# A change to a kernel

A Trainium2 kernel in raw Bass. Each change is traced through the code before it is run; then its result is given, and at the end why.

## The inputs

From the reference program:

~~~python
kernel_name = 'mk_decoder_preln_d1_seqx_r8_b0f0e4'
~~~

The reference program's inputs, by name, type and shape:

~~~text
x: float32 [64, 64, 128]
ctx_1024: float32 [64, 64, 128]
L0_attn_Wv: float32 [128, 128]
L0_attn_bv: float32 [128]
L0_attn_Wo: float32 [128, 128]
L0_attn_bo: float32 [128]
L0_ffn_router_w: float32 [7, 128]
L0_ffn_routing_bias: float32 [7]
L0_ffn_sw1: float32 [352, 128]
L0_ffn_sw2: float32 [128, 352]
L0_ffn_sw3: float32 [352, 128]
L0_ffn_ew1: float32 [7, 352, 128]
L0_ffn_ew2: float32 [7, 128, 352]
L0_ffn_ew3: float32 [7, 352, 128]
~~~

## The kernel

This version passes the check below. Parts that the changes do not touch are left out, as marked.

~~~python
from contextlib import ExitStack
import concourse.bass as bass
from concourse import mybir
P = 128
D = 128
S = 64
B = 64
H = 16
DK = D // H
NB = P // S
U = B // NB
G = 2
HG = H // G
HP = H // 2
E = 7
NE = E + 1
I = 352
NTOK = B * S
CH = 3
LAST = I - (CH - 1) * P
SLOTS = (NTOK + E * (P - 1)) // P
NROW = 4
HALF = D + 2
# ... lines 24 to 26 left out
END = 4
# ... lines 28 to 30 left out
RING = 8
CHUNK = 4
FIRST = U - END
VW = 2 * 2 * DK
K_DIRECT = 1
NOWHERE = 1.0e6
EPS = 1e-5
# ... lines 38 to 43 left out
AX = mybir.AxisListType
def build(nc, x, ctxk, ctxv, wv, bv, wo, bo, rw, rb, wup, wdn, ident, hmask, tri, small, tokens, out):
    ctx = ExitStack()
    with ctx:
        def sb(name, shape, dt=F32):
            return ctx.enter_context(nc.sbuf_tensor(name, shape, dt))
        sems = {}
        def sem(name):
            if name not in sems:
                sems[name] = ctx.enter_context(nc.semaphore(name))
            return sems[name]
        ring = sb("ring", [P, RING * (NB * HG * S + 2 * 2 * P)])
        kx = ring[:, 0:RING * NB * HG * S].rearrange("p (u b h k) -> p u b h k", u=RING, b=NB, h=HG)
        vx = ring[:, RING * NB * HG * S:].rearrange("p (u c) -> p u c", u=RING)
        hs_all = ring[:, 0:SLOTS * ROW].rearrange("p (s c) -> p s c", s=SLOTS)
        rows_all = sb("rows_all", [P, U, ROW])
        h_all = rows_all[:, :, 0:D]
        meta = rows_all[:, :, WT:HALF]
        x_all = rows_all[:, :, HALF:HALF + D]
# ... lines 63 to 65 left out
        early_y = [spare[:, 380 + 2 * CH * P + D * i:380 + 2 * CH * P + D * (i + 1)] for i in range(EARLY)]
        hT_all = sb("hT_all", [P, U, D])
        wup_sb = sb("wup_sb", [P, NE, 2 * I])
# ... lines 69 to 78 stand in the diff
        obias = sb("obias", [P, D])
        rb_sb = sb("rb_sb", [P, E])
        id_sb = sb("id_sb", [P, P])
# ... lines 82 to 89 left out
        mhalf = sb("mhalf", [P, 2])
# ... lines 91 to 93 left out
        mv = [sb(f"mv{i}", [P, 3, 2]) for i in range(2)]
        ve = sb("ve", [P, 3])
        rs = [sb(f"rs{i}", [P, 3]) for i in range(2)]
        nmean = [sb(f"nmean{i}", [P, 3]) for i in range(2)]
        NORM = {"s": 0, "p": 1, "x": 2}
        xn = {k: sb(f"xn_{k}", [P, D]) for k in "ps"}
        xnT = sb("xnT", [P, D])
        pT = sb("pT", [P, P])
        qT = sb("qT", [P, P])
        k_s = sb("k_s", [P, NB, HG, S])
        v_s = [sb(f"v_s{i}", [P, 2 * 2 * P]) for i in range(2)]
        mx = {k: sb(f"mx_{k}", [P, G, HG]) for k in "sx"}
        pr = {k: sb(f"pr_{k}", [P, G, HG, S]) for k in "sx"}
        prT = {k: sb(f"prT_{k}", [P, G, 4, P]) for k in "sx"}
        oT = {k: sb(f"oT_{k}", [P, G, P]) for k in "sx"}
        rden = {k: sb(f"rden_{k}", [P, HP, 2]) for k in "sx"}
# ... lines 110 to 115 stand in the diff
        ps_o = {"s": bank[4], "x": bank[5]}
        ps_wT = {k: ps_o[k][:, 0:G * P].rearrange("p (g q) -> p g q", g=G) for k in "sx"}
        ps_w = {k: ps_o[k][:, G * P:] for k in "sx"}
# ... lines 119 to 124 stand in the diff
        place_x = sb("place_x", [P, U - LATE], I32)
        token = [sb(f"token{i}", [P, 1], I32) for i in range(NROW)]
        routed_rows = sb("routed_rows", [P, END, D])
# ... lines 128 to 136 left out
        rt = {n: sb(f"rt_{n}", [P, U, E]) for n in ("l", "cl", "q", "pr", "t", "ml", "key", "eq", "oh")}
# ... lines 138 to 144 left out
        load = lambda eng, dst, src, name: eng.dma_start(dst, src).then_inc(sem(name), 16)
# ... lines 146 to 150 left out
        def at(unit):
            return unit + 1
        def steps(eng, body, n, head, tail, turn=2):
# ... lines 154 to 160 left out
        LAG = {"norm": 0, "xT": 0, "proj": 1, "S_s": 1, "soft_s": 2, "out": 3, "xb": 3, "q": 4, "pv_x": 5, "on_x": 6, "st_x": 7}
        LAST_LAG = max(LAG.values())
        px_turn = lambda t: t + 1
# ... lines 164 to 169 stand in the diff
                body(t, u, lambda k: 0 <= u[k] < U)
        def wait_apart(eng, *waits):
# ... lines 172 to 193 left out
        def _(sp):
# ... lines 195 to 197 left out
            load(sp, bv_sb[:], bv.rearrange("(p o) -> p o", o=1), "l_first")
            load(sp, hmask_sb[:], hmask, "l_first")
            load(sp, bvall_sb[:], bv.partition_broadcast(P), "l_bv")
# ... lines 201 to 207 stand in the diff
                place = slice(CHUNK * (c % 2), CHUNK * (c % 2 + 1))
                for g in range(G):
# ... lines 210 to 219 left out
            def cross_values(u):
                if u >= RING:
                    sp.wait_ge(sem("x_pv"), G * (u - RING + 1))
# ... lines 223 to 226 left out
            def keys(c, q, half):
                if c < 2 and q == 0 and half == 0:
                    sp.wait_ge(sem(f"kx_zero{c}"), 2 - c)
                if c >= 2 and q == 0 and half == 0:
                    sp.wait_ge(sem("x_sc"), CHUNK * (c - 1))
                if c >= K_DIRECT and q == 0 and half == 0:
# ... lines 233 to 239 stand in the diff
                             on["s"][S * b:S * (b + 1), :, :, :].rearrange("p a c d -> p (a c) d"), "s_out")
                if 0 <= t - 3 < U:
# ... lines 242 to 248 stand in the diff
                    load(sp, orow[u["out"] % 2][:], o_rows[u["out"], :, :], f"w_rows{u['out'] % 2}")
                for q, half in key_parts(t):
                    keys(t // CHUNK, q, half)
                if t == CHUNK - 1:
# ... lines 253 to 258 stand in the diff
                    load(sp, small_sb[:], small.partition_broadcast(P), "l_router")
                if t == U - 2:
                    load(sp, tok_sb[:], tokens, "l_router")
# ... lines 262 to 264 left out
            def prefill_of_step(t):
                first, last = [min(max(s - 6, 0), U - 6) + min(max(s - 14, 0), SLOTS - U + 6) for s in (t, t + 1)]
# ... lines 267 to 299 left out
                sp.wait_ge(sem("e_done"), k + 1)
                load(sp, out_units[:, FIRST + k, :], x_all[:, FIRST + k, :], "e_out")
            sp.wait_ge(sem("e_out"), 16 * END)
        N_FIRST, N_SECOND, N_ROUTER = 16 * 4, 16 * 3, 16 * 4
        V_UNIT = 16 * 2
# ... lines 305 to 308 left out
        def _(pool):
            nc.gpsimd.memset(mhalf[:], -0.5).then_inc(sem("ready"), 1)
            nc.gpsimd.memset(zero[:], 0.0).then_inc(sem("zeroed"), 1)
            for i in range(2):
                nc.gpsimd.memset(mv[i][:], 1.0).then_inc(sem("mv_set"), 1)
            nc.gpsimd.memset(nowhere_row[:, 0:TOK], 0.0).then_inc(sem("nowhere"), 1)
# ... lines 315 to 320 stand in the diff
                nc.gpsimd.memset(v_s[i][:], 0.0).then_inc(sem("v_zero"), 1)
            pool.wait_ge(sem("v_zero"), 2)
            for i in range(2):
                for h2 in range(2):
                    nc.gpsimd.memset(sums_of(v_s[i], h2), 1.0).then_inc(sem("v_ones"), 1)
            pool.wait_ge(sem("v_ones"), 4)
            pool.wait_ge(sem("ready"), 1)
            def normed(k, t, u, dst, free):
                i = t % 2
                if free is not None and u >= 1:
                    pool.wait_ge(sem(free), u)
                nc.gpsimd.tensor_scalar(dst, x_all[:, u, :], nmean[i][:, NORM[k]:NORM[k] + 1], rs[i][:, NORM[k]:NORM[k] + 1],
                                        ALU.add, ALU.mult).then_inc(sem(f"{k}_xn"), 1)
            def body(t, u, live):
# ... lines 335 to 337 left out
                    pool.wait_ge(sem("s_mv"), at(u["q"]))
                    if u["q"] >= 1:
                        pool.wait_ge(sem("s_qT"), u["q"])
                    nc.gpsimd.tensor_scalar(xn["s"][:], x_all[:, u["q"], :], mv[i][:, 0, 0:1], None,
                                            ALU.subtract).then_inc(sem("s_xn"), 1)
# ... lines 343 to 346 left out
                        pool.wait_ge(sem("x_mv"), at(u["st_x"]))
                    nc.gpsimd.tensor_scalar(ve[:, 1:3], mv[i][:, 1:3, 1], EPS, None, ALU.add).then_inc(sem("px_ve"), 1)
                    if u["norm"] >= 2:
                        pool.wait_ge(sem("p_xn"), min(u["norm"] - 1, U))
                    if u["st_x"] >= 2:
                        pool.wait_ge(sem("x_xn"), u["st_x"] - 1)
                    nc.gpsimd.tensor_scalar(nmean[i][:, 1:3], mv[i][:, 1:3, 0], -1.0, None, ALU.mult).then_inc(sem("px_mean"), 1)
                if live("xb"):
                    if u["xb"] == 0:
                        pool.wait_ge(sem("obias"), 1)
                    pool.wait_ge(sem("p_xn"), at(u["xb"]))
                    nc.gpsimd.tensor_tensor(x_all[:, u["xb"], :], x_all[:, u["xb"], :], obias[:], ALU.add).then_inc(sem("p_xb"), 1)
                if live("q"):
                    pool.wait_ge(sem("s_mv"), at(u["q"]))
                    if u["q"] >= 1:
                        pool.wait_ge(sem("s_rs"), u["q"])
                    nc.gpsimd.tensor_scalar(ve[:, 0:1], mv[i][:, 0, 1:2], EPS, float(DK), ALU.add, ALU.mult).then_inc(sem("s_ve"), 1)
                if live("norm") or live("st_x"):
                    pool.wait_ge(sem("px_ve"), px_turn(t))
                    nc.gpsimd.tensor_tensor(rs[i][:, 1:3], ve[:, 1:3], mhalf[:], ALU.pow).then_inc(sem("px_rs"), 1)
                if t == 1:
                    pool.wait_ge(sem("px_rs"), px_turn(t))
                    pool.wait_ge(sem("px_mean"), px_turn(t))
                    normed("p", t, u["norm"], xn["p"][:], "p_xT")
                if live("proj"):
                    pool.wait_ge(sem("p_pT"), at(u["proj"]))
                    if u["proj"] >= 1:
                        pool.wait_ge(sem("s_sc"), u["proj"])
# ... lines 375 to 378 left out
                    pool.wait_ge(sem("px_rs"), px_turn(t))
                    pool.wait_ge(sem("px_mean"), px_turn(t))
                if live("norm") and t != 1:
                    normed("p", t, u["norm"], xn["p"][:], "p_xT")
                if live("on_x"):
                    pool.wait_ge(sem("x_on"), at(u["on_x"]))
                    nc.gpsimd.tensor_tensor(x_all[:, u["on_x"], :], x_all[:, u["on_x"], :],
                                            on["x"][:].rearrange("p a c d -> p (a c d)"), ALU.add).then_inc(sem("x_x"), 1)
                if live("q"):
                    if u["q"] >= 2:
                        pool.wait_ge(sem("x_exp"), G * (u["q"] - 1))
                    pool.wait_ge(sem("s_ve"), at(u["q"]))
                    nc.gpsimd.tensor_tensor(rs[i][:, 0:1], ve[:, 0:1], mhalf[:, 0:1], ALU.pow).then_inc(sem("s_rs"), 1)
                if live("st_x"):
                    normed("x", t, u["st_x"], h_all[:, u["st_x"], :], None)
# ... lines 394 to 400 stand in the diff
                pool.wait_ge(sem("up_out"), at(n))
                nc.gpsimd.tensor_tensor(g, g, early_up[n % 2], ALU.mult).then_inc(sem("early_g"), 1)
            pool.wait_ge(sem("x_xn"), U)
# ... lines 404 to 453 left out
        def _(pe):
            def keep_clock(n, into):
                for _ in range(n):
                    nc.tensor.matmul(into[:, 0:2 * P], nowhere_row[:, 0:P], nowhere_row[:, 0:2 * P], start=True, stop=True)
# ... lines 458 to 461 left out
            def scores(k, u, q, keys):
                if u >= 1:
                    pe.wait_ge(sem(f"{k}_prT"), G * u)
                for g, b in ((0, 0), (1, 1), (0, 1), (1, 0)):
                    last = nc.tensor.matmul(ps_s[k][g][S * b:S * (b + 1), :], q[S * g:S * (g + 1), S * b:S * (b + 1)],
                                            keys[S * g:S * (g + 1), b, :, :].rearrange("p h k -> p (h k)"),
                                            start=True, stop=True)
                last.then_inc(sem(f"{k}_sc"), 1)
            def turn(k, u, g):
                pe.wait_ge(sem(f"{k}_exp"), G * u + g + 1)
                for i in range(4):
                    last = nc.tensor.transpose(ps_s[k][g][:, i * P:(i + 1) * P],
                                               pr[k][:, g, 2 * i:2 * i + 2, :].rearrange("p h k -> p (h k)"), id_sb[:])
                last.then_inc(sem(f"{k}_turn"), 1)
            def weigh(k, u, g, values):
                pe.wait_ge(sem(f"{k}_prT"), G * u + g + 1)
                if g == 0 and u >= 1:
                    pe.wait_ge(sem(f"{k}_on"), u)
                for b in range(NB):
                    for i in range(4):
                        pair = NB * (4 * g + i) + b
                        last = nc.tensor.matmul(ps_wT[k][VW * i:VW * (i + 1), g, S * b:S * (b + 1)],
                                                values[:, VW * pair:VW * (pair + 1)],
                                                prT[k][:, g, i, S * b:S * (b + 1)], start=True, stop=True,
                                                tile_position=(0, VW * i))
                last.then_inc(sem(f"{k}_pv"), 1)
            def turn_back(k, u):
                pe.wait_ge(sem(f"{k}_oe"), at(u))
                for g in range(G):
# ... lines 491 to 506 stand in the diff
            def cross_scores(u):
                if u % CHUNK == 0:
                    pe.wait_ge(sem(f"l_kx{u // CHUNK % 2}"), keys_landed(u // CHUNK))
                pe.wait_ge(sem("x_q"), at(u))
                scores("x", u, qT, kx[:, u % RING, :, :, :])
            def cross_weighed(u):
                pe.wait_ge(sem(f"l_vx{u % RING}"), V_UNIT * (u // RING + 1))
                weigh("x", u, 0, vx[:, u % RING, :])
                weigh("x", u, 1, vx[:, u % RING, :])
            def turn_output(u):
                pe.wait_ge(sem(f"w_rows{u % 2}"), 16 * (u // 2 + 1))
                if u == 0:
                    pe.wait_ge(sem("obias"), 1)
                if u >= 1:
                    pe.wait_ge(sem("x_q"), u)
                nc.tensor.transpose(ps_oT, orow[u % 2][:], id_sb[:]).then_inc(sem("s_oT"), 1)
            def project(u):
                pe.wait_ge(sem("s_onT"), at(u))
                nc.tensor.matmul(ps_wo, onT[:], wo_sb[:], start=True, stop=True).then_inc(sem("s_wo"), 1)
            def body(t, u, live):
# ... lines 527 to 530 left out
                if live("proj"):
                    pe.wait_ge(sem("p_xnT"), at(u["proj"]))
                    for b in range(NB):
                        for j in range(4):
                            h2, k = j // 2, S * b + VW * (j % 2)
                            last = nc.tensor.matmul(
                                ps_v[VW * j:VW * (j + 1), S * b:S * (b + 1)], xnT[:, k:k + VW],
                                wv_sb[:].rearrange("p (a c d) -> p c a d", a=HP, c=2)[:, h2, :, :], start=True, stop=True,
                                tile_position=(0, VW * j))
                    last.then_inc(sem("p_pv"), 1)
                    for j in range(4):
                        rows = slice(VW * j, VW * (j + 1))
                        last = nc.tensor.matmul(ps_pT[rows, :], wv_sb[:, rows], xnT[:], start=True, stop=True, tile_position=(0, VW * j))
# ... lines 544 to 550 stand in the diff
                if live("on_x"):
                    turn_back("x", u["on_x"])
                if live("q"):
# ... lines 554 to 559 left out
                if live("soft_s"):
                    pe.wait_ge(sem("p_v"), at(u["soft_s"]))
                    weigh("s", u["soft_s"], 0, v_s[u["soft_s"] % 2][:])
                    weigh("s", u["soft_s"], 1, v_s[u["soft_s"] % 2][:])
                if live("xT"):
                    pe.wait_ge(sem("p_xn"), at(u["xT"]))
                    if u["xT"] >= 1:
                        pe.wait_ge(sem("p_v"), u["xT"])
                        pe.wait_ge(sem("p_pT"), u["xT"])
# ... lines 569 to 574 stand in the diff
                    project(u["out"])
                if t == 1:
                    keep_clock(3, bank[3])
                if live("S_s"):
# ... lines 579 to 634 stand in the diff
            pe.wait_ge(sem("r_hTall"), len(HT_BATCHES))
            def up(n, p, weights, tokens):
                for ps, first, done in ((ps_gate, 0, "f_gate"), (ps_up, I, "f_up")):
                    for c in range(CH):
                        start = first + min(c * P, I - P)
                        last = nc.tensor.matmul(ps[p][:, c * P:(c + 1) * P], weights[:, start:start + P], tokens,
                                                start=True, stop=True)
                    last.then_inc(sem(done), 1)
# ... lines 643 to 718 left out
        def _(act):
# ... lines 720 to 725 left out
            def exp(k, t, u, g):
                act.wait_ge(sem(f"{k}_sub"), G * u + g + 1)
                if k == "x":
                    act.wait_ge(sem("s_rs"), at(u))
                nc.scalar.activation(pr[k][:, g, :, :], pr[k][:, g, :, :], ACT.Exp,
                                     scale=rs[t % 2][:, 0:1] if k == "x" else float(DK) ** -0.5).then_inc(sem(f"{k}_exp"), 1)
            def turned(k, u, g):
                act.wait_ge(sem(f"{k}_turn"), G * u + g + 1)
                if u >= 1:
                    act.wait_ge(sem(f"{k}_pv"), G * (u - 1) + g + 1)
                nc.scalar.copy(prT[k][:, g, :, :].rearrange("p i q -> p (i q)"), ps_s[k][g]).then_inc(sem(f"{k}_prT"), 1)
            def evicted(k, u):
                act.wait_ge(sem(f"{k}_pv"), G * at(u))
                if u >= 1:
                    act.wait_ge(sem(f"{k}_ot"), u)
                nc.scalar.copy(oT[k][:], ps_wT[k]).then_inc(sem(f"{k}_oe"), 1)
            def bulk_of_step(t):
# ... lines 743 to 748 left out
                if t in k_steps:
                    c, b, half = k_steps.index(t) // 4 + 1, k_steps.index(t) // 2 % 2, k_steps.index(t) % 2
                    units = slice(RING * c + CHUNK * half, RING * c + CHUNK * (half + 1))
                    load(act, kpack[:, units, b, :], ctxk[S * b:S * (b + 1), units, :], f"k_packed{c}")
                if t in (24, 25):
                    half = slice(I * (t - 24), I * (t - 23))
                    load(act, wup_sb[:, E, half], wup[:, E, half], "l_shared")
                if t in (26, 27, 28):
                    down_weights(act, t - 26, slice(E, NE), "l_shared")
            def turned_rows(n):
# ... lines 759 to 765 stand in the diff
                    act.wait_ge(sem("x_sc"), u)
                nc.scalar.copy(qT[:], ps_qT).then_inc(sem("x_q"), 1)
            def output(u):
                act.wait_ge(sem("s_oT"), at(u))
                if u >= 1:
                    act.wait_ge(sem("s_wo"), u)
                nc.scalar.copy(onT[:], ps_oT).then_inc(sem("s_onT"), 1)
            def body(t, u, live):
# ... lines 774 to 783 left out
                        act.wait_ge(sem("s_sc"), u["proj"])
                    nc.scalar.activation(pT[:], ps_pT, ACT.Identity, bias=bv_sb[:, 0:1]).then_inc(sem("p_pT"), 1)
# ... lines 786 to 790 left out
                        act.wait_ge(sem("s_pv"), G * (u["proj"] - 1))
# ... lines 792 to 795 left out
                    last.then_inc(sem("p_v"), 1)
# ... lines 797 to 808 left out
                if live("xT"):
# ... lines 810 to 813 left out
                    nc.scalar.copy(xnT[:], ps_xT).then_inc(sem("p_xnT"), 1)
                if t == 1:
                    act.wait_ge(sem("vx_zero"), 1)
                    for h2 in range(2):
                        ones = sums_of(vx[:, :, :].rearrange("p u c -> p (u c)"), h2)
                        nc.scalar.activation(ones, zero[S * h2:S * (h2 + 1), 0:1].unsqueeze(2).broadcast_to(list(ones.shape)),
                                             ACT.Exp).then_inc(sem("vx_ready"), 1)
                if t == 2:
                    nc.scalar.copy(kx_second, zero[:, 0:1].broadcast_to([P, CHUNK * NB * HG * S])).then_inc(sem("kx_zero1"), 1)
# ... lines 823 to 851 stand in the diff
                if not early_unit(n):
                    act.wait_ge(sem("f_down"), at(n) - 2)
# ... lines 854 to 856 left out
            nc.scalar.activation(rt["q"][:], rt["cl"][:], ACT.Exp, scale=-1.0).then_inc(sem("exped"), 1)
            def up_out(n, p):
# ... lines 859 to 861 left out
                nc.scalar.copy(early_up[p], ps_up[p][:, 0:CH * P]).then_inc(sem("up_out"), 1)
# ... lines 863 to 905 left out
        def _(dve):
            done = [0]
            def link(ins):
                done[0] += 1
                ins.then_inc(sem("chain"), 1)
                dve.wait_ge(sem("chain"), done[0])
            nc.vector.memset(kx[:, 0:CHUNK // 2, :, :, :], 0.0).then_inc(sem("kx_zero0"), 1)
            def moments(k, u):
                if u >= 1:
                    dve.wait_ge(sem(f"{k}_mv"), u)
                nc.vector.bn_stats(st[k][:], x_all[:, u, :]).then_inc(sem(f"{k}_st"), 1)
            def mean_variance(k, t, u):
                dve.wait_ge(sem(f"{k}_st"), at(u))
                dve.wait_ge(sem("mv_set"), 2)
                if k == "s" and u >= 2:
                    dve.wait_ge(sem("s_ve"), u - 1)
                    dve.wait_ge(sem("s_xn"), u - 1)
                if k != "s" and t >= 2:
                    dve.wait_ge(sem("px_ve"), px_turn(t - 2))
                    dve.wait_ge(sem("px_mean"), px_turn(t - 2))
                nc.vector.bn_aggr(mv[t % 2][:, NORM[k], :], st[k][:]).then_inc(sem(f"{k}_mv"), 1)
            def scores_of(k, g):
                return ps_s[k][g].rearrange("p (h k) -> p h k", h=HG)
            both = lambda k: (psum[:, 0:2, :] if k == "s" else psum[:, 2:4, :]).rearrange("p g (h k) -> p g h k", h=HG)
            def maxima(k, u):
                dve.wait_ge(sem(f"{k}_sc"), at(u))
                nc.vector.tensor_reduce(mx[k][:], both(k), AX.X, ALU.max).then_inc(sem(f"{k}_mx"), G)
            def soften_both(k, u):
                dve.wait_ge(sem(f"{k}_mx"), G * at(u))
                if u >= 1:
                    dve.wait_ge(sem(f"{k}_turn"), G * u)
                nc.vector.tensor_tensor(pr[k][:], both(k), mx[k][:].unsqueeze(3).broadcast_to([P, G, HG, S]),
                                        ALU.subtract).then_inc(sem(f"{k}_sub"), G)
            def soften(k, u, g):
                dve.wait_ge(sem(f"{k}_mx"), G * u + g + 1)
                if u >= 1:
                    dve.wait_ge(sem(f"{k}_turn"), G * (u - 1) + g + 1)
                nc.vector.tensor_tensor(pr[k][:, g, :, :], scores_of(k, g), mx[k][:, g, :].unsqueeze(2).broadcast_to([P, HG, S]),
                                        ALU.subtract).then_inc(sem(f"{k}_sub"), 1)
            weighed = lambda k: ps_w[k].rearrange("p (a s c d) -> p a s c d", a=HP, s=2, c=2)
            def invert(k, u):
                dve.wait_ge(sem(f"{k}_ot"), at(u))
                nc.vector.reciprocal(rden[k][:], weighed(k)[:, :, 1, :, 0]).then_inc(sem(f"{k}_rden"), 1)
            def normalise(k, u):
                dve.wait_ge(sem(f"{k}_rden"), at(u))
                if k == "s" and u >= 1:
                    dve.wait_ge(sem("s_out"), 16 * NB * u)
                if k == "x" and u >= 1:
                    dve.wait_ge(sem("x_x"), u)
                nc.vector.tensor_tensor(on[k][:], weighed(k)[:, :, 0, :, :], rden[k][:].unsqueeze(3).broadcast_to([P, HP, 2, DK]),
                                        ALU.mult).then_inc(sem(f"{k}_on"), 1)
            X_LOADS = {0: ("l_x0", 16), 2: ("l_x1", 16), 4: ("l_x4", 16), **{n: (f"l_x{n}", 16 if n == RING else 32) for n in range(RING, U, 4)}}
            def body(t, u, live):
                if live("st_x"):
                    dve.wait_ge(sem("x_x"), at(u["st_x"]))
# ... lines 961 to 969 left out
                    dve.wait_ge(sem("p_xb"), at(u["q"]))
                    dve.wait_ge(sem("s_wo"), at(u["q"]))
# ... lines 972 to 975 left out
                    dve.wait_ge(sem("s_x"), at(u["q"]))
# ... lines 977 to 988 left out
                if live("q"):
                    maxima("x", u["q"])
                    soften_both("x", u["q"])
                if t == 1:
# ... lines 993 to 1010 stand in the diff
                g = gT[p][:].rearrange("p c q -> p (c q)")
                nc.vector.tensor_tensor(g, g, ps_up[p][:, 0:CH * P], ALU.mult).then_inc(sem("f_g"), 1)
            def shared_row(n, p):
                early = isinstance(n, int) and n < EARLY
                dve.wait_ge(sem("y_out" if early else "f_down"), at(n))
                nc.vector.scalar_tensor_tensor(
                    x_all[:, n, :], early_y[n] if early else ps_y[p], r1["c1"][:, n:n + 1] if isinstance(n, int) else r1["c1"][:, bass.ds(n, 1)],
                    x_all[:, n, :], ALU.mult, ALU.add).then_inc(sem("f_y"), 1)
            def b_step(n, k):
                gated(n + 1, (k + 1) % 2)
                if not first_unit(n):
# ... lines 1022 to 1030 stand in the diff
            nc.vector.tensor_scalar(rt["ml"][:], rt["cl"][:], KNEE, None, ALU.min)
            link(nc.vector.tensor_scalar(rt["t"][:], rt["q"][:], Q_KNEE, Q_KNEE, ALU.min, ALU.subtract))
            link(nc.vector.scalar_tensor_tensor(rt["key"][:], rt["t"][:], -8.0, rt["ml"][:], ALU.mult, ALU.add))
# ... lines 1034 to 1037 left out
            nc.vector.tensor_tensor(rt["oh"][:], rt["t"][:], bce(r1["win"][:, :]), ALU.is_equal).then_inc(sem("chosen"), 1)
            dve.wait_ge(sem("chosen"), 1)
            weights = [
                lambda: nc.vector.tensor_tensor(rt["pr"][:], rt["q"][:], rt["oh"][:], ALU.mult),
# ... lines 1042 to 1061 left out
                lambda: nc.vector.tensor_reduce(r1["pos"][:], et["pos"][:].rearrange("p e u -> p u e"), AX.X, ALU.add)]
            nc.vector.tensor_copy(meta[:, :, 1], tok_sb[:])
            AHEAD = 5
# ... lines 1065 to 1071 stand in the diff
                    places[k]().then_inc(sem("place_steps"), 1)
                if k + AHEAD < len(weights):
# ... lines 1074 to 1079 left out
            nc.vector.tensor_scalar(place_h[:], r1["pos"][:, LATE:U], 2.0, None, ALU.mult).then_inc(sem("placed"), 1)
            nc.vector.tensor_scalar(place_x[:], r1["pos"][:, LATE:U], 2.0, 1.0, ALU.mult, ALU.add).then_inc(sem("placed"), 1)
# ... lines 1082 to 1141 left out
            def end_row(k, done):
                dve.wait_ge(sem("f_down"), at(SLOTS + FIRST + k))
# ... lines 1144 to 1163 stand in the diff
    import numpy as np
    import concourse.bacc as bacc
# ... lines 1166 to 1193 left out
~~~

## The check

Each version is built for the chip and then run in the instruction-level simulator with its race detector on. The run must end, and the outputs must be finite and agree with the reference within bounds. A version can fail by a data race, a semaphore race, a deadlock, NaN or inf, wrong values, a read of memory that it has not written, or a refusal by the build. The simulator fills memory that was never written with NaN and refuses most reads of bytes that still belong to an earlier tile. The race detector takes semaphore waits and drains, with what follows from them, as order. Queue order serves between TensorE's matmuls and transposes, except in the row-tile case below; on another engine it does not order a compute instruction's write after an earlier compute instruction's read, whatever the distance. It also counts as data races, when nothing orders them, two engines on one PSUM bank and 32-partition quadrant, reads included; two matmuls from different row tiles of one tiling mode into one bank and quadrant; and two Pool instructions in which different Q7 cores both read or both write the same 16 partitions, the cores being counted from each operand's start partition. A wait on an engine's compute instruction covers its earlier compute instructions. Most reads of SBUF or PSUM bytes last written under another tensor's name are refused, padding included.

## Change 1, to the kernel above

~~~diff
--- before.py
+++ after.py
@@ -69,10 +69,12 @@
         wdn_sb = sb("wdn_sb", [P, NE, CH, D])
         wv_sb = sb("wv_sb", [P, D])
         wo_sb = sb("wo_sb", [P, D])
-        rw_sb = sb("rw_sb", [P, E])
+        rw_sb = sb("rw_sb", [P, VW])
         bv_sb = sb("bv_sb", [P, 1])
         bvall_sb = sb("bvall_sb", [P, D])
         dmask = sb("dmask", [P, DK])
+        gmask = sb("gmask", [P, P // H])
+        wo_turn = sb("wo_turn", [P, DK, D])
         bvh = sb("bvh", [P, H])
         bvrows_sb = sb("bvrows_sb", [P, P])
         bo_sb = sb("bo_sb", [P, D])
@@ -110,6 +112,14 @@
         on = {k: sb(f"on_{k}", [P, HP, 2, DK]) for k in "sx"}
         orow = [sb(f"orow{i}", [P, D]) for i in range(2)]
         onT = sb("onT", [P, D])
+        spread = k_s[:].rearrange("p b h k -> p (b h k)").rearrange("p (d m) -> p d m", d=DK)
+        half_spread = lambda b, n: spread[S * b:S * (b + 1), 4 * n:4 * (n + 1), S * b:S * (b + 1)].rearrange(
+            "p d (h q) -> p d h q", h=H)
+        half_source = lambda b, n: on["s"][S * b:S * (b + 1), :, :, 4 * n:4 * (n + 1)].rearrange(
+            "p a c d -> p d (a c)").unsqueeze(3).broadcast_to([S, 4, H, 4])
+        half_mask = lambda b: gmask[S * b:S * (b + 1), 4 * b:4 * (b + 1)].unsqueeze(1).unsqueeze(1).broadcast_to([S, 4, H, 4])
+        lgT = v_s[0]
+        ve_last, rs_last = sb("ve_last", [P, 1]), sb("rs_last", [P, 1])
         psum = ctx.enter_context(nc.psum_tensor("psum", [P, 8, 512], F32))
         bank = [psum[:, i, :] for i in range(8)]
         ps_s = {"s": [bank[0], bank[1]], "x": [bank[2], bank[3]]}
@@ -119,6 +129,10 @@
         ps_xT = ps_pT = bank[6][:, 0:P]
         ps_v = bank[6][:, P:2 * P]
         ps_qT = ps_oT = ps_wo = ps_bias = bank[7][:, 0:P]
+        ps_last = bank[4][:, 0:P]
+        ps_lgT = bank[7]
+        ps_lg = bank[5].rearrange("p (i j c) -> p j i c", i=4, j=4)
+        hT_bank = [bank[0], bank[6], bank[4], bank[6], bank[2], bank[3], bank[0], bank[2], bank[3], bank[2]]
         ps_r = bank[6][:, 512 - U * E:].rearrange("p (u e) -> p u e", e=E)
         place = sb("place", [P, U], I32)
         place_h = sb("place_h", [P, U - LATE], I32)
@@ -164,6 +178,7 @@
         HT_BATCHES = [range(4 * n, 4 * n + 4) for n in range(7)] + [range(28, 30), range(30, 31), range(31, 32)]
         FIRST_HT = 33
         LAST_FULL = U + LAG["soft_s"]
+        TILED = 16
         def phase_a(body, first=0, last=U + LAST_LAG):
             for t in range(first, last):
                 u = {k: t - d for k, d in LAG.items()}
@@ -201,7 +216,7 @@
             load(sp, x_all[:, 2:4, :], xv[:, 2:4, :], "l_x1")
             load(sp, bo_sb[:], bo.partition_broadcast(P), "l_second")
             load(sp, wo_sb[:], wo, "l_second")
-            load(sp, rw_sb[:], rw, "l_second")
+            load(sp, rw_sb[:, 0:E], rw, "l_second")
             load(sp, x_all[:, 4:RING, :], xv[:, 4:RING, :], "l_x4")
             def cross_keys(c, heads):
                 units = slice(CHUNK * c, CHUNK * (c + 1))
@@ -233,7 +248,7 @@
                     sp.wait_ge(sem(f"k_packed{c // 2}"), 16 * NB * (1 if c == 1 else 2))
                 cross_keys(c, (2 * q + half,))
             def body(t, u, live):
-                if live("out"):
+                if live("out") and u["out"] < U - 1:
                     sp.wait_ge(sem("s_on"), at(u["out"]))
                     for b in range(NB):
                         load(sp, o_dram[u["out"], b, :, :, :].rearrange("h q d -> q h d"),
@@ -242,7 +257,7 @@
                     if t == 3:
                         sp.wait_ge(sem("vx_ready"), 2)
                     cross_values(t - 3)
-                if live("out"):
+                if live("out") and u["out"] < U - 1:
                     sp.wait_ge(sem("s_out"), 16 * NB * at(u["out"]))
                     if u["out"] >= 2:
                         sp.wait_ge(sem("s_oT"), at(u["out"]) - 2)
@@ -253,6 +268,8 @@
                     load(sp, x_all[:, RING:RING + 4, :], xv[:, RING:RING + 4, :], f"l_x{RING}")
                 for tile in prefill_of_step(t):
                     load(sp, hs_tiles[:, tile, 0:HALF], nowhere_row[:, 0:HALF], "prefilled")
+                if 16 <= t < 16 + P // H:
+                    load(sp, wo_turn[H * (t - 16):H * (t - 15), :, :], wo.rearrange("(q d) e -> q d e", d=DK), "l_turn")
                 if t == U - 4:
                     load(sp, rb_sb[:], rb.partition_broadcast(P), "l_router")
                 if t == U - 3:
@@ -315,6 +332,7 @@
             nc.gpsimd.memset(nowhere_row[:, HALF:ROW], 0.0).then_inc(sem("nowhere"), 1)
             nc.gpsimd.memset(nowhere_row[:, TOK:HALF], NOWHERE).then_inc(sem("nowhere"), 1)
             nc.gpsimd.memset(et["pad"][:], 0.0).then_inc(sem("pad_zero"), 1)
+            nc.gpsimd.memset(rw_sb[:, E:VW], 0.0).then_inc(sem("pad_zero"), 1)
             nc.gpsimd.memset(rows_all[:, :, HALF + D:ROW], 0.0).then_inc(sem("row_ends"), 1)
             pool.wait_ge(sem("row_ends"), 1)
             for i in range(2):
@@ -394,7 +412,56 @@
                 if t == 2:
                     nc.gpsimd.memset(wdn_sb[0:P - LAST, :, CH - 1, :], 0.0).then_inc(sem("overlap_zero"), 1)
                     pool.wait_ge(sem("overlap_zero"), 1)
-            phase_a(body)
+            phase_a(body, last=LAST_FULL)
+            def root_s(t, u):
+                i = t % 2
+                pool.wait_ge(sem("s_mv"), at(u))
+                pool.wait_ge(sem("s_rs"), u)
+                nc.gpsimd.tensor_scalar(ve[:, 0:1], mv[i][:, 0, 1:2], EPS, float(DK), ALU.add, ALU.mult).then_inc(sem("s_ve"), 1)
+                pool.wait_ge(sem("x_exp"), G * (u - 1))
+                pool.wait_ge(sem("s_ve"), at(u))
+                nc.gpsimd.tensor_tensor(rs[i][:, 0:1], ve[:, 0:1], mhalf[:, 0:1], ALU.pow).then_inc(sem("s_rs"), 1)
+            def add_x(u):
+                pool.wait_ge(sem("x_on"), at(u))
+                nc.gpsimd.tensor_tensor(x_all[:, u, :], x_all[:, u, :],
+                                        on["x"][:].rearrange("p a c d -> p (a c d)"), ALU.add).then_inc(sem("x_x"), 1)
+            def finish_x(t, u):
+                i = t % 2
+                pool.wait_ge(sem("x_mv"), at(u))
+                nc.gpsimd.tensor_scalar(ve[:, 1:3], mv[i][:, 1:3, 1], EPS, None, ALU.add).then_inc(sem("px_ve"), 1)
+                pool.wait_ge(sem("p_xn"), U)
+                pool.wait_ge(sem("x_xn"), u - 1)
+                nc.gpsimd.tensor_scalar(nmean[i][:, 1:3], mv[i][:, 1:3, 0], -1.0, None, ALU.mult).then_inc(sem("px_mean"), 1)
+                pool.wait_ge(sem("px_ve"), px_turn(t))
+                nc.gpsimd.tensor_tensor(rs[i][:, 1:3], ve[:, 1:3], mhalf[:], ALU.pow).then_inc(sem("px_rs"), 1)
+                pool.wait_ge(sem("px_rs"), px_turn(t))
+                pool.wait_ge(sem("px_mean"), px_turn(t))
+                normed("x", t, u, h_all[:, u, :], None)
+            pool.wait_ge(sem("p_xn"), U)
+            nc.gpsimd.tensor_tensor(x_all[:, U - 1, :], x_all[:, U - 1, :], obias[:], ALU.add).then_inc(sem("p_xb"), 1)
+            pool.wait_ge(sem("s_sc"), U)
+            nc.gpsimd.memset(spread, 0.0).then_inc(sem("pad_zero"), 1)
+            pool.wait_ge(sem("s_on"), U)
+            pool.wait_ge(sem("prepared"), 2)
+            pool.wait_ge(sem("pad_zero"), 3)
+            for n in range(2):
+                nc.gpsimd.tensor_tensor(half_spread(1, n), half_source(1, n), half_mask(1), ALU.mult).then_inc(sem(f"z_spread{n}"), 1)
+            for n in range(2):
+                pool.wait_ge(sem(f"z_spread{n}"), 2)
+            pool.wait_ge(sem("s_mv"), U - 1)
+            pool.wait_ge(sem("s_qT"), U - 2)
+            nc.gpsimd.tensor_scalar(xn["s"][:], x_all[:, U - 2, :], mv[0][:, 0, 0:1], None, ALU.subtract).then_inc(sem("s_xn"), 1)
+            add_x(U - 4)
+            root_s(34, U - 2)
+            finish_x(34, U - 5)
+            root_s(35, U - 1)
+            finish_x(35, U - 4)
+            add_x(U - 3)
+            finish_x(36, U - 3)
+            add_x(U - 2)
+            finish_x(37, U - 2)
+            pool.wait_ge(sem("z_ve"), 1)
+            nc.gpsimd.tensor_tensor(rs_last[:], ve_last[:], mhalf[:, 0:1], ALU.pow).then_inc(sem("z_rs"), 1)
             for n in range(EARLY):
                 g = gT[n % 2][:].rearrange("p c q -> p (c q)")
                 pool.wait_ge(sem("f_act"), at(n))
@@ -491,16 +558,29 @@
                     last = nc.tensor.transpose(ps_w[k][:, P * g:P * (g + 1)], oT[k][:, g, :], id_sb[:])
                 last.then_inc(sem(f"{k}_ot"), 1)
             def turn_rows(n):
-                if n >= 2:
-                    pe.wait_ge(sem("r_hTall"), n - 1)
                 pe.wait_ge(sem("x_xn"), HT_BATCHES[n][-1] + 1)
                 for k, unit in enumerate(HT_BATCHES[n]):
-                    last = nc.tensor.transpose(bank[n % 2][:, P * k:P * (k + 1)], h_all[:, unit, :], id_sb[:])
+                    last = nc.tensor.transpose(hT_bank[n][:, P * k:P * (k + 1)], h_all[:, unit, :], id_sb[:])
                 last.then_inc(sem("r_hT"), 1)
-            def route(n, half=None):
+            def route_tiled():
+                pe.wait_ge(sem("r_hTall"), 4)
+                pe.wait_ge(sem("pad_zero"), 2)
+                pe.wait_ge(sem("x_q"), U)
+                for j in range(4):
+                    last = nc.tensor.matmul(ps_lgT[VW * j:VW * (j + 1), :], rw_sb[:],
+                                            hT_all[:, 4 * j:4 * (j + 1), :].rearrange("p u d -> p (u d)"),
+                                            start=True, stop=True, tile_position=(0, VW * j))
+                last.then_inc(sem("r_tiled"), 1)
+            def turn_logits():
+                pe.wait_ge(sem("r_lgT"), 1)
+                pe.wait_ge(sem("x_on"), U - 1)
+                for i in range(4):
+                    last = nc.tensor.transpose(bank[5][:, P * i:P * (i + 1)], lgT[:, P * i:P * (i + 1)], id_sb[:])
+                last.then_inc(sem("r_lg"), 1)
+            def route(n):
                 pe.wait_ge(sem("r_hTall"), n + 1)
-                for unit in HT_BATCHES[n] if half is None else HT_BATCHES[n][2 * half:2 * half + 2]:
-                    nc.tensor.matmul(ps_r[:, unit, :], hT_all[:, unit, :], rw_sb[:], start=True, stop=True).then_inc(sem("r_r"), 1)
+                for unit in HT_BATCHES[n]:
+                    nc.tensor.matmul(ps_r[:, unit, :], hT_all[:, unit, :], rw_sb[:, 0:E], start=True, stop=True).then_inc(sem("r_r"), 1)
             def query(u):
                 pe.wait_ge(sem("s_xn"), at(u))
                 nc.tensor.transpose(ps_qT, xn["s"][:], id_sb[:]).then_inc(sem("s_qT"), 1)
@@ -544,7 +624,7 @@
                     last.then_inc(sem("p_p"), 1)
                 if t == 2:
                     pe.wait_ge(sem("l_second"), N_SECOND)
-                    pe.wait_ge(sem("bvrows"), 1)
+                    pe.wait_ge(sem("prepared"), 2)
                     nc.tensor.matmul(ps_bias, bvrows_sb[:], wo_sb[:], start=True, stop=True).then_inc(sem("bias"), 1)
                 if t in (1, 2, 3):
                     keep_clock(1 if t == 1 else 4, bank[3])
@@ -569,6 +649,9 @@
                     nc.tensor.transpose(ps_xT, xn["p"][:], id_sb[:]).then_inc(sem("p_xT"), 1)
                 if live("out"):
                     turn_output(u["out"])
+                if t == FIRST_HT:
+                    pe.wait_ge(sem("s_prT"), G * U)
+                    turn_rows(0)
                 if live("soft_s"):
                     turn_back("s", u["soft_s"])
                 if live("out"):
@@ -579,56 +662,63 @@
                     pe.wait_ge(sem("s_khd"), at(u["S_s"]))
                     scores("s", u["S_s"], pT, k_s)
                 if t == FIRST_HT:
-                    pe.wait_ge(sem("s_prT"), G * U)
-                    pe.wait_ge(sem("p_v"), U)
-                    pe.wait_ge(sem("p_pT"), U)
-                    turn_rows(0)
-                    turn_rows(1)
+                    turn_back("x", U - 4)
                 if live("q"):
                     turn("x", u["q"], 0)
                     turn("x", u["q"], 1)
             phase_a(body, last=LAST_FULL)
+            def project_last(n):
+                pe.wait_ge(sem("pad_zero"), 3)
+                pe.wait_ge(sem(f"z_spread{n}"), 2)
+                for d in range(4 * n, 4 * (n + 1)):
+                    last = nc.tensor.matmul(ps_last, spread[:, d, :], wo_turn[:, d, :], start=(d == 0), stop=(d == DK - 1))
+                if n == 1:
+                    last.then_inc(sem("s_wo"), 1)
+            def scores_last():
+                pe.wait_ge(sem("r_hTall"), 1)
+                pe.wait_ge(sem("x_q"), U)
+                scores("s", U, qT, kx[:, (U - 1) % RING, :, :, :])
+            def weigh_last(g):
+                pe.wait_ge(sem(f"l_vx{(U - 1) % RING}"), V_UNIT * (U // RING))
+                pe.wait_ge(sem("r_hTall"), 3)
+                weigh("s", U, g, vx[:, (U - 1) % RING, :])
+            pe.wait_ge(sem("l_turn"), 16 * (P // H))
+            project_last(0)
+            project_last(1)
             query(U - 2)
-            turn_back("x", U - 4)
-            route(0, 0)
+            turn_rows(1)
             cross_scores(U - 2)
+            query(U - 1)
+            pe.wait_ge(sem("s_x"), U)
+            turn_rows(2)
             cross_weighed(U - 3)
-            route(0, 1)
-            route(1, 0)
-            turn_rows(2)
-            turn_output(U - 1)
-            route(1, 1)
-            project(U - 1)
+            pe.wait_ge(sem("r_hTall"), 2)
             turn_rows(3)
+            scores_last()
+            turn_back("x", U - 3)
+            route_tiled()
             turn("x", U - 2, 0)
             turn("x", U - 2, 1)
-            query(U - 1)
-            turn_back("x", U - 3)
-            route(2, 0)
-            cross_scores(U - 1)
+            turn("s", U, 0)
+            pe.wait_ge(sem("x_prT"), G * (U - 1) - 1)
+            turn_rows(4)
             cross_weighed(U - 2)
-            route(2, 1)
-            turn_rows(4)
-            route(3, 0)
-            route(3, 1)
-            pe.wait_ge(sem("s_on"), U)
-            keep_clock(2, bank[4])
-            turn("x", U - 1, 0)
-            turn("x", U - 1, 1)
+            turn("s", U, 1)
             turn_back("x", U - 2)
-            route(4, 0)
-            cross_weighed(U - 1)
             turn_rows(5)
-            turn_back("x", U - 1)
-            route(4, 1)
+            weigh_last(0)
+            weigh_last(1)
             turn_rows(6)
+            route(4)
+            turn_back("s", U)
             route(5)
+            route(6)
+            turn_logits()
             turn_rows(7)
-            route(6)
+            route(7)
             turn_rows(8)
-            route(7)
+            route(8)
             turn_rows(9)
-            route(8)
             route(9)
             pe.wait_ge(sem("l_shared"), 16 * (2 + CH))
             pe.wait_ge(sem("overlap_zero"), 1)
@@ -759,7 +849,7 @@
                 act.wait_ge(sem("r_hT"), n + 1)
                 units = HT_BATCHES[n]
                 nc.scalar.copy(hT_all[:, units[0]:units[-1] + 1, :].rearrange("p u d -> p (u d)"),
-                               bank[n % 2][:, 0:P * len(units)]).then_inc(sem("r_hTall"), 1)
+                               hT_bank[n][:, 0:P * len(units)]).then_inc(sem("r_hTall"), 1)
             def query(u):
                 act.wait_ge(sem("s_qT"), at(u))
                 if u >= 1:
@@ -823,29 +913,35 @@
                 if live("q"):
                     exp("x", t, u["q"], 1)
             phase_a(body, last=LAST_FULL)
-            step = {u: u + LAG["q"] for u in (U - 2, U - 1)}
-            turned_rows(0)
-            turned_rows(1)
+            def exp_last(g):
+                act.wait_ge(sem("s_sub"), G * U + g + 1)
+                act.wait_ge(sem("s_rs"), U)
+                nc.scalar.activation(pr["s"][:, g, :, :], pr["s"][:, g, :, :], ACT.Exp, scale=rs[1][:, 0:1]).then_inc(sem("s_exp"), 1)
+            def logits_out():
+                act.wait_ge(sem("r_tiled"), 1)
+                nc.scalar.copy(lgT[:], ps_lgT).then_inc(sem("r_lgT"), 1)
             turned("x", U - 3, 0)
             turned("x", U - 3, 1)
+            turned_rows(0)
             query(U - 2)
+            turned_rows(1)
+            query(U - 1)
+            turned_rows(2)
             evicted("x", U - 3)
-            output(U - 1)
-            turned_rows(2)
-            exp("x", step[U - 2], U - 2, 0)
-            exp("x", step[U - 2], U - 2, 1)
+            turned_rows(3)
+            exp("x", U + 2, U - 2, 0)
+            exp("x", U + 2, U - 2, 1)
+            exp_last(0)
             turned("x", U - 2, 0)
-            query(U - 1)
             turned("x", U - 2, 1)
-            turned_rows(3)
+            exp_last(1)
             evicted("x", U - 2)
             turned_rows(4)
-            exp("x", step[U - 1], U - 1, 0)
-            exp("x", step[U - 1], U - 1, 1)
-            turned("x", U - 1, 0)
-            turned("x", U - 1, 1)
-            evicted("x", U - 1)
-            for n in range(5, len(HT_BATCHES)):
+            turned_rows(5)
+            evicted("s", U)
+            turned_rows(6)
+            logits_out()
+            for n in range(7, len(HT_BATCHES)):
                 turned_rows(n)
             def silu(n, p):
                 act.wait_ge(sem("f_gate"), at(n))
@@ -993,18 +1089,83 @@
                     nc.vector.memset(kx[:, CHUNK // 2:CHUNK, :, :, :], 0.0).then_inc(sem("kx_zero0"), 1)
                     dve.wait_ge(sem("l_first"), N_FIRST)
                     dve.wait_ge(sem("l_bv"), 16)
+                    nc.vector.tensor_reduce(gmask[:], id_sb[:].rearrange("p (g r) -> p g r", r=H), AX.X, ALU.add).then_inc(sem("prepared"), 1)
                     link(nc.vector.tensor_reduce(dmask[:], id_sb[:].rearrange("p (h d) -> p d h", d=DK), AX.X, ALU.add))
                     link(nc.vector.tensor_tensor(bvall_sb[:].rearrange("p (h d) -> p h d", d=DK),
                                                  bvall_sb[:].rearrange("p (h d) -> p h d", d=DK),
                                                  dmask[:, :].unsqueeze(1).broadcast_to([P, H, DK]), ALU.mult))
                     link(nc.vector.tensor_reduce(bvh[:], bvall_sb[:].rearrange("p (h d) -> p h d", d=DK), AX.X, ALU.add))
                     nc.vector.tensor_copy(bvrows_sb[:].rearrange("p (b h r) -> p b h r", b=NB, h=H),
-                                          bvh[:, :].unsqueeze(1).unsqueeze(3).broadcast_to([P, NB, H, S // H])).then_inc(sem("bvrows"), 1)
+                                          bvh[:, :].unsqueeze(1).unsqueeze(3).broadcast_to([P, NB, H, S // H])).then_inc(sem("prepared"), 1)
                 if t == 2:
                     dve.wait_ge(sem("l_second"), N_SECOND)
                     dve.wait_ge(sem("bias"), 1)
                     nc.vector.tensor_tensor(obias[:], ps_bias, bo_sb[:], ALU.add).then_inc(sem("obias"), 1)
-            phase_a(body)
+            phase_a(body, last=LAST_FULL)
+            def residual(u, ps):
+                dve.wait_ge(sem("p_xb"), at(u))
+                dve.wait_ge(sem("s_wo"), at(u))
+                nc.vector.tensor_tensor(x_all[:, u, :], ps, x_all[:, u, :], ALU.add).then_inc(sem("s_x"), 1)
+                dve.wait_ge(sem("s_x"), at(u))
+                moments("s", u)
+            def moments_x(u):
+                dve.wait_ge(sem("x_x"), at(u))
+                moments("x", u)
+            def soften_last(g):
+                dve.wait_ge(sem("s_sc"), at(U))
+                nc.vector.tensor_reduce(mx["s"][:, g, :], scores_of("s", g), AX.X, ALU.max).then_inc(sem("s_mx"), 1)
+                soften("s", U, g)
+            def turned_last(g):
+                dve.wait_ge(sem("s_turn"), G * U + g + 1)
+                dve.wait_ge(sem("s_pv"), G * (U - 1) + g + 1)
+                nc.vector.tensor_copy(prT["s"][:, g, :, :].rearrange("p i q -> p (i q)"), ps_s["s"][g]).then_inc(sem("s_prT"), 1)
+            moments_x(U - 5)
+            invert("s", U - 1)
+            normalise("s", U - 1)
+            dve.wait_ge(sem("pad_zero"), 3)
+            dve.wait_ge(sem("s_on"), U)
+            for n in range(2):
+                nc.vector.tensor_tensor(half_spread(0, n), half_source(0, n), half_mask(0), ALU.mult).then_inc(sem(f"z_spread{n}"), 1)
+            residual(U - 2, ps_wo)
+            mean_variance("x", 34, U - 5)
+            mean_variance("s", 34, U - 2)
+            invert("x", U - 4)
+            normalise("x", U - 4)
+            residual(U - 1, ps_last)
+            moments_x(U - 4)
+            mean_variance("s", 35, U - 1)
+            dve.wait_ge(sem("s_mv"), U)
+            dve.wait_ge(sem("s_qT"), U - 1)
+            nc.vector.tensor_scalar(xn["s"][:], x_all[:, U - 1, :], mv[1][:, 0, 0:1], None, ALU.subtract).then_inc(sem("s_xn"), 1)
+            mean_variance("x", 35, U - 4)
+            maxima("x", U - 2)
+            soften_both("x", U - 2)
+            soften_last(0)
+            soften_last(1)
+            invert("x", U - 3)
+            normalise("x", U - 3)
+            turned_last(0)
+            moments_x(U - 3)
+            mean_variance("x", 36, U - 3)
+            turned_last(1)
+            invert("x", U - 2)
+            normalise("x", U - 2)
+            moments_x(U - 2)
+            invert("s", U)
+            mean_variance("x", 37, U - 2)
+            dve.wait_ge(sem("s_rden"), at(U))
+            nc.vector.tensor_tensor(on["s"][:], weighed("s")[:, :, 0, :, :], rden["s"][:].unsqueeze(3).broadcast_to([P, HP, 2, DK]),
+                                    ALU.mult).then_inc(sem("s_on"), 1)
+            dve.wait_ge(sem("s_on"), at(U))
+            nc.vector.tensor_tensor(x_all[:, U - 1, :], x_all[:, U - 1, :], on["s"][:].rearrange("p a c d -> p (a c d)"),
+                                    ALU.add).then_inc(sem("x_x"), 1)
+            moments_x(U - 1)
+            mean_variance("x", 38, U - 1)
+            dve.wait_ge(sem("x_mv"), U)
+            nc.vector.tensor_scalar(ve_last[:], mv[0][:, 2, 1:2], EPS, None, ALU.add).then_inc(sem("z_ve"), 1)
+            dve.wait_ge(sem("z_rs"), 1)
+            nc.vector.tensor_scalar(h_all[:, U - 1, :], x_all[:, U - 1, :], mv[0][:, 2, 0:1], rs_last[:, 0:1],
+                                    ALU.subtract, ALU.mult).then_inc(sem("x_xn"), 1)
             def gated(n, p):
                 dve.wait_ge(sem("f_act"), at(n))
                 dve.wait_ge(sem("f_up"), at(n))
@@ -1022,9 +1183,13 @@
                     shared_row(n - 1, (k - 1) % 2)
             bce = lambda a: a.unsqueeze(2).broadcast_to([P, U, E])
             bcu = lambda a: a.unsqueeze(1).broadcast_to([P, U, E])
-            dve.wait_ge(sem("r_r"), U)
             dve.wait_ge(sem("l_router"), N_ROUTER)
-            link(nc.vector.tensor_tensor(rt["l"][:], ps_r, bcu(rb_sb[:, :]), ALU.add))
+            dve.wait_ge(sem("r_lg"), 1)
+            link(nc.vector.tensor_tensor(rt["l"][:, 0:TILED, :].rearrange("p (j i) e -> p j i e", j=4), ps_lg[:, :, :, 0:E],
+                                         rb_sb[:, :].unsqueeze(1).unsqueeze(1).broadcast_to([P, 4, 4, E]), ALU.add))
+            dve.wait_ge(sem("r_r"), U - TILED)
+            link(nc.vector.tensor_tensor(rt["l"][:, TILED:, :], ps_r[:, TILED:, :],
+                                         rb_sb[:, :].unsqueeze(1).broadcast_to([P, U - TILED, E]), ALU.add))
             nc.vector.tensor_scalar(rt["cl"][:], rt["l"][:], -50.0, 50.0, ALU.max, ALU.min).then_inc(sem("clipped"), 1)
             dve.wait_ge(sem("exped"), 1)
             link(nc.vector.tensor_scalar(rt["q"][:], rt["q"][:], 1.0, None, ALU.add))
@@ -1065,7 +1230,7 @@
             for k in range(-AHEAD, len(places)):
                 if k == 0:
                     dve.wait_ge(sem("counted"), 1)
-                    dve.wait_ge(sem("pad_zero"), 1)
+                    dve.wait_ge(sem("pad_zero"), 2)
                 if k >= 0:
                     if k > 0:
                         dve.wait_ge(sem("place_steps"), k)
@@ -1144,20 +1309,18 @@
                 nc.vector.scalar_tensor_tensor(
                     x_all[:, FIRST + k, :], ps_y[k % 2], r1["c1"][:, FIRST + k:FIRST + k + 1], x_all[:, FIRST + k, :],
                     ALU.mult, ALU.add).then_inc(sem(done), 1)
-            def end_routed(k, done):
+            def end_routed(k):
                 dve.wait_ge(sem(f"e_rows{k // 2 * 2}"), 16)
-                nc.vector.tensor_tensor(x_all[:, FIRST + k, :], x_all[:, FIRST + k, :], routed_rows[:, k, :],
-                                        ALU.add).then_inc(sem(done), 1)
+                return nc.vector.tensor_tensor(x_all[:, FIRST + k, :], x_all[:, FIRST + k, :], routed_rows[:, k, :], ALU.add)
             for k in range(2):
                 gated(SLOTS + FIRST + k + 1, (k + 1) % 2)
                 end_row(k, "f_y")
             gated(SLOTS + FIRST + 3, 1)
             dve.wait_ge(sem("f_y"), SLOTS + FIRST + 2)
             for k in range(2):
-                end_routed(k, "e_done")
+                end_routed(k).then_inc(sem("e_done"), 1)
             for k in range(2, END):
-                end_routed(k, "e_added")
-            dve.wait_ge(sem("e_added"), END - 2)
+                link(end_routed(k))
             for k in range(2, END):
                 end_row(k, "e_done")
 def kernel(**inputs):
~~~

### Trace

1. Hunks in order:
- `rw_sb` widens to `[P, VW]`; new `gmask`, `wo_turn`.
- `spread` is a view of `k_s`, `lgT` of `v_s[0]`; new `ve_last`, `rs_last`.
- Bank views: `ps_last` (4), `ps_lgT` (7), `ps_lg` (5), table `hT_bank`; `TILED = 16`.
- SP: narrower `rw` load, no store or reload for unit 31, eight `wo_turn` loads.
- Pool: memset of `rw_sb[:, E:VW]`; `phase_a` stops at `LAST_FULL` = 34; hand-written tail.
- PE: `turn_rows` loses its wait; tiled routing, `project_last`, `scores_last`, `weigh_last`, a new tail order.
- ACT: new tail. DVE: `gmask`, `prepared`, new tail, split logits, `pad_zero` 2, and `link` in place of `e_added`.

2. What remains after t=33: out 31, xb 31, q 30 and 31, pv_x 29 to 31, on_x 28 to 31, st_x 27 to 31. Unit 31's cross attention moves to the "s" buffers as index 32.
The tail supplies each: `p_xb` for 31, `root_s` for 30 and 31, `add_x` for 28 to 30, `finish_x` for 27 to 30. DVE does unit 31's add and norm. No unit is missing.

3. Does `spread`/`wo_turn` give the same projection? The store `"h q d -> q h d"` makes row h*4+q//16, column (q%16)*8+d. `half_spread` puts on[q,h,d] at column 64b+4h+j, masked by `gmask` (p//16 == 4b+j). `wo_turn` row p holds `wo[(p%16)*8+d]`, repeated over eight 16-partition loads. Eight matmuls over d, `start=(d == 0)`, sum exactly that; off-diagonal blocks are zero from the memset. The algebra agrees.

4. `spread` bytes: `k_s` is last read by the scores of unit 31, and `pool.wait_ge(sem("s_sc"), U)` precedes the memset. `pad_zero` reaches 1, 2, 3, all from Pool. Pool's half starts at partition 64, so cores 0 to 3 write where cores 4 to 7 did the memset; `pool.wait_ge(sem("pad_zero"), 3)` stands between, and both `z_spread` waits come before the next Pool work. DVE's half waits `pad_zero` 3 too.
DVE never waits on `prepared` before reading `gmask`. The following `link(... dmask ...)` waits on a later DVE instruction, which covers it.

5. `on["s"]` is rewritten for index 32. Pool's read is behind `z_spread`, PE waits for 2, `s_wo` reaches 32, and DVE's `residual(U - 1, ps_last)` waits for that. The DMA reader of unit 30 is covered by `s_out` at 16*2*31 in `normalise`.

6. Bank 4: `project_last` comes after `s_on` 32 (through `z_spread`), so DVE has left the bank, and ACT's eviction preceded `turn_back`. `turn_rows(2)` writes it after `pe.wait_ge(sem("s_x"), U)`; `weigh_last` writes after `r_hTall` 3. Clean.

7. Bank 6: the removed waits were `p_v` U and `p_pT` U. At t=33 PE waits `p_v` 32 for soft_s of 31, and ACT issues `p_pT` before `p_v`, so both are covered. `turn_rows(1)` fills columns 0 to 511, including `ps_r`'s place; `turn_rows(3)` waits `r_hTall` 2, and `route(4)` waits `r_hTall` 5 before writing logits there. `r_r` gains 4+4+4+2+1+1 = 16 = `U - TILED`.

8. Banks 0 to 3. Bank 0: batch 0 after `s_prT` 64; `scores_last` after `r_hTall` 1; batch 6 after `weigh_last(0)`'s `s_prT` 65, which DVE gives after reading the bank.
Bank 2: batch 4 after `x_prT` 61, the copy of unit 30, g=0; batch 7 after `route(4)`; batch 9 after `route(7)` (`r_hTall` 8).
Bank 3: batch 5 after `cross_weighed(U - 2)` has waited `x_prT` 62; batch 8 after `route(5)`. In `scores_last` g=0 always goes to bank 0 and g=1 to bank 1, so the two row tiles never share a bank.

9. Bank 7: `query(U - 2)` follows `s_xn` 31, which follows `s_mv` 31 and thus the residual read of `ps_wo`. `query(U - 1)` follows `cross_scores(U - 2)`, which waits `x_q` 31. `route_tiled` waits `x_q` 32. `logits_out` reads before ACT's `turned_rows(7)`, so `r_hTall` 10 covers it for later writers.

10. Bank 5: `turn_logits` waits `x_on` 31. DVE then reads `ps_lg`, and nothing makes `up` wait for that. Could an expert matmul hit bank 5 first? The banks of `ps_gate`, `ps_up` and `ps_y` are left out. The definition of `up_out` follows ACT's `rt["q"]` activation, which must follow the clip; early products through `up_out`, and so their `ps_y`, come behind the DVE read. Only a gate or up buffer in bank 5 would collide, and no printed line shows one.

11. Logits: `lgT[32j+c, 128i+token]` transposes to column 128i+32j+c, unit 4j+i. `ps_lg` reads j, i, c, and `"p (j i) e"` matches. `rw_sb` padding is zeroed and PE waits `pad_zero` 2. `v_s[0]` was last read by weigh of unit 30, earlier on PE than `r_tiled`. `[P, 512]` fits.

12. Moments: x unit 31 has t=38, so `mv[0]`, which `ve_last` reads; it waits `px_ve` and `px_mean` 37, given by `finish_x(36)`. s unit 31 uses `mv[1]`, and `exp_last` uses `rs[1]` after `s_rs` 32. `root_s(35, 31)` waits `x_exp` 60, so unit 29's use of `rs[1]` is over. `finish_x` waits `x_xn` u-1 before reusing `nmean[i]` and `rs[i]`. DVE writes `xn["s"]` after `s_qT` 31.

13. Mixed increments: `s_xn` 32, `x_x` 32, `x_xn` 32 and `s_prT` 65 come from another engine than before. DVE first waits `s_qT` 31, `x_x` 31, `z_rs` and `s_turn`, which follow the earlier increments. No ambiguous wait arises.

14. Deadlock walk. DVE `normalise("s", 31)` releases the spreads; PE projects; Pool gives `s_xn` 31 after DVE's `s_mv` 31; PE `query(30)`; ACT `x_q` 31; PE `cross_scores(30)`. DVE passes `moments_x(28)`, because Pool's `add_x(28)` needs only `x_on` 29, whose `turn_back` now stands in t=33. DVE gives `s_xn` 32 and PE goes on to `scores_last`.
`turn("x", 30)` needs `x_sub` 62 and `s_rs` 31; `exp_last(0)` needs `s_sc` 33 and `s_rs` 32. All sit ahead.
`cross_weighed(30)` needs `x_on` 30, which DVE gives before `turned_last(0)`. `turned_last(1)` follows `moments_x(29)`, fed by `add_x(29)` after `finish_x(35, 28)`. `turn_logits` needs ACT's `logits_out`, after `turned_rows(6)`, which needs only 28 normed rows. The last unit goes DVE, Pool (`z_rs`), DVE, then `turn_rows(9)`. No cycle appears. Whether an unprinted line still waits for an "x" count of unit 31 (now only 31 units) cannot be seen.

15. Operands: `half_spread` has three free dimensions, as `normalise` already has; DVE's half starts both inputs at partition 0. Space grows by about 4.2 KiB, mostly `wo_turn`; no total can be formed. The end rows' `link` waits after each add, which replaces `e_added`.

16. Weighing: no printed line fails. The riskiest new accesses are the `ps_lg` read in bank 5, closed only as far as `up_out` stands behind the clip, and unit 31's use of bank 4, closed by `s_x` U and `r_hTall` 3. A pass is the likelier result, with an unordered PSUM access as the main alternative.

Verdict before the run: it passes the check (chance of passing: 72 in 100).

### Result

The version passed the check. It also gave the right result on a Trainium2 chip.

## Why change 1 passed

A near version failed with a data race:

~~~text
RaceCondition: Serialization hazard (Pool instruction with Q7 core 4 writing SBUF partitions 64-79 then Pool instruction with Q7 core 0 writing SBUF partitions 64-79): the earlier instruction is Pool instruction #365 and engine Pool is only synchronized with Pool instructions through #361 when the current instruction issues; two Q7 cores both reading, or both writing, the same 16 SBUF partitions at the same time can corrupt data and hang the Pool engine (seen on trn2 hardware). Make the Pool engine wait for the earlier instruction's completion before it issues the current one.
Earlier instruction:
[cut]
~~~

From that version to this one (the hunks that bear on the fault; 4 others are left out):

~~~diff
--- before.py
+++ after.py
@@ -441,10 +441,12 @@
             nc.gpsimd.tensor_tensor(x_all[:, U - 1, :], x_all[:, U - 1, :], obias[:], ALU.add).then_inc(sem("p_xb"), 1)
             pool.wait_ge(sem("s_sc"), U)
-            for b in range(NB):
-                nc.gpsimd.memset(spread[S * b:S * (b + 1), :, S * (1 - b):S * (2 - b)], 0.0).then_inc(sem("pad_zero"), 1)
+            nc.gpsimd.memset(spread, 0.0).then_inc(sem("pad_zero"), 1)
             pool.wait_ge(sem("s_on"), U)
             pool.wait_ge(sem("prepared"), 2)
+            pool.wait_ge(sem("pad_zero"), 3)
             for n in range(2):
                 nc.gpsimd.tensor_tensor(half_spread(1, n), half_source(1, n), half_mask(1), ALU.mult).then_inc(sem(f"z_spread{n}"), 1)
+            for n in range(2):
+                pool.wait_ge(sem(f"z_spread{n}"), 2)
             pool.wait_ge(sem("s_mv"), U - 1)
             pool.wait_ge(sem("s_qT"), U - 2)
~~~

The easiest place to break is Pool's half of `spread`. `half_spread(1, n)` starts at partition 64. Pool's Q7 cores are counted from an operand's start partition, so core 0 writes partitions 64-79. A full-width operand has core 4 there. The message and the check state the rule: two cores both writing the same 16 partitions, with no wait between, is a hazard, whichever bytes they write.

The near version cleared `spread` with two memsets, one per `b`. The `b` = 1 memset starts at partition 64, and no wait for the Pool work issued just before it stands in front of it (`pool.wait_ge(sem("p_xn"), U)` covers only older work). The earlier instruction has core 4 on 64-79, so it is full-width; likely it is the `p_xb` add into `x_all[:, U - 1, :]`, with that memset as the later one. The message names no pair.

Here `nc.gpsimd.memset(spread, 0.0)` is full-width, so core 4 writes 64-79 in it as in the add. `pool.wait_ge(sem("pad_zero"), 3)` then holds `half_spread(1, n)` until the memset, and what Pool issued before it, has finished. In the other direction, the loop waiting for `z_spread{n}` at 2 keeps the following full-width `xn["s"]` work behind both half products.

The trace in hindsight. The forecast was right. Step 4 decided it: it saw cores 0 to 3 writing where cores 4 to 7 had worked, and named both the `pad_zero` 3 wait and the `z_spread` waits. It set this only against the memset; the same wait also covers the earlier `p_xb` add, the likely partner in the near version. Step 16 ranked banks 5 and 4 as riskiest instead.

Recounted: `pad_zero` 3, `r_r` 16, `x_prT` 61, `s_prT` 65 and `px_ve` 37 hold. Steps 10 and 14 left doubts on omitted lines: a gate or up buffer in bank 5, and a leftover wait for an "x" count of unit 31. The pass settles both for the simulator; the correct chip result speaks for that run.

To carry over. When a Pool instruction is split or moved to an operand starting at partition 64, recount its Q7 cores from that start. Check that a wait on Pool's own earlier full-width work stands before it and one on it stands before the next full-width work, even where the tensors differ.
